# A change to a kernel

A Trainium2 kernel in raw Bass. Each change is traced through the code before it is run; then its result is given, and at the end why.

## The inputs

From the reference program:

~~~python
kernel_name = 'mk_xattn_ffn_d1_seqx_r8_f3c8b1'
~~~

The reference program's inputs, by name, type and shape:

~~~text
x: float32 [64, 64, 256]
ctx_2048: float32 [64, 64, 256]
L0_xattn_Wq: float32 [64, 64]
L0_xattn_bq: float32 [64]
L0_xattn_Wk: float32 [64, 64]
L0_xattn_bk: float32 [64]
L0_xattn_Wv: float32 [64, 64]
L0_xattn_bv: float32 [64]
L0_xattn_Wo: float32 [64, 64]
L0_xattn_bo: float32 [64]
L0_ffn_Wr: float32 [16, 256]
L0_ffn_bias: float32 [16]
L0_ffn_Wg: float32 [16, 256, 128]
L0_ffn_Wu: float32 [16, 256, 128]
L0_ffn_Wd: float32 [16, 128, 256]
L0_ffn_sWg: float32 [256, 128]
L0_ffn_sWu: float32 [256, 128]
L0_ffn_sWd: float32 [128, 256]
~~~

## The kernel

This version passes the check below. Parts that the changes do not touch are left out, as marked.

~~~python
import itertools
from contextlib import ExitStack
import concourse.bass as bass
from concourse import mybir
ALU = mybir.AluOpType
ACT = mybir.ActivationFunctionType
AX = mybir.AxisListType
F32 = mybir.dt.float32
BF16 = mybir.dt.bfloat16
I32 = mybir.dt.int32
class Step:
    def __init__(self, r, i=None, turn=4):
        self.r, self.i, self.turn = r, i, turn
    def batch(self, off=0):
        return self.r + off if self.i is None else self.turn * self.i + (self.r + off)
    def pair(self, off=0):
        h = (self.r + off) // 2
        return h if self.i is None else self.turn // 2 * self.i + h
    def mod(self, n, off=0):
        return (self.r + off) % n
    def odd_pair(self, off=0):
        return (self.r + off) // 2 % 2
    def value(self, per_batch, add):
        v = per_batch * self.r + add
        return v if self.i is None else (self.turn * per_batch) * self.i + v
    def pairs(self, off, per=1, add=0):
        v = per * ((self.r + off) // 2) + add
        return v if self.i is None else (self.turn // 2 * per) * self.i + v
    def turns(self, off, n, per, add=0):
        v = per * ((self.r + off) // n) + add
        return v if self.i is None else (self.turn // n * per) * self.i + v
    def has(self, off, n=64):
        return self.i is not None or 0 <= self.r + off < n
def wait(eng, sem, value, most=None):
    if isinstance(value, int):
        if most is not None:
            value = min(value, most)
        if value <= 0:
            return
    eng.wait_ge(sem, value)
def xattn_moe(nc, x, ctx_in, w6, bias6, rope, ident_in, w_router, b_router, w_gu, w_down,
              shared_gu, shared_down, counts, below, out):
    NB, C, T = 64, 64, 256
    P = 128
    H, D = 8, 8
    ORDER = (0, 2, 4, 6, 1, 3, 5, 7)
    NP = NB // 2
    PARTS = 3
    KR = PARTS * PARTS * D
    MROW = 96
    SCALE = float(D) ** -0.5
    EPS = 1e-5
    E, I = 16, 128
    TT = NP
    NS = 79
    SLOT_NUMBERS = 80
    ROW = T + 4
    BIG = 1024.0
    REGION = 4224
    BLANK = E * REGION
    RING = 12
    GROUP = 4
    SIZES = (4,) * 7 + (2, 2)
    GROUPS = len(SIZES)
    W = GROUP * E
    NC = GROUPS * E
    def first_of(g):
        return sum(SIZES[:g])
    def ranked(g, ops):
        return 1 + sum(16 + n for n in SIZES[:g]) + ops
    def placed(g, k):
        return ranked(g, 12 + SIZES[g] + 2 * k + 2)
    EARLY = 28
    SPOTS = ((64, 3), (64, 5), (64, 7), (65, 3), (65, 6), (66, 3), (67, 4), (68, 1), (68, 4), (68, 6), (69, 1), (69, 4),
             (69, 6), (70, 0), (70, 2), (70, 4), (70, 6), *((71, k) for k in range(8)), *((72, k) for k in range(6)))
    def slots_for(g):
        return (2 * P * first_of(g + 1) + E * (P - 1)) // P
    LATE_COPY = 28
    PLACED = [(8 * g + 17, 6) for g in range(6)] + [(62, 6), (66, 4), (69, 2)]
    slots = nc.dram_tensor("slots", (BLANK + P, ROW), F32, kind="Internal").ap()
    results = nc.dram_tensor("results", (2 * TT * P, T), F32, kind="Internal").ap()
    SLOTS = PARTS + 2 * PARTS - 1
    WIDE = 62
    scratch = nc.dram_tensor("parts", (NP, SLOTS, P, T), BF16, kind="Internal").ap()
    with ExitStack() as stack:
        def sb(name, shape, dt=F32):
            return stack.enter_context(nc.sbuf_tensor(name, shape, dt))
        def psum(name):
            return stack.enter_context(nc.psum_tensor(name, [P, 512], F32))
        def sem(name):
            return stack.enter_context(nc.semaphore(name))
        X = sb("X", [P, NP, T])
# ... lines 93 to 95 left out
        bias = sb("bias", [P, 6])
        w_qk = sb("w_qk", [P, 2, P])
        by_dim = sb("by_dim", [P, P])
        bias_qk = sb("bias_qk", [P, 4])
        turned = sb("turned", [P, T])
        beff = sb("beff", [P, 1])
        tab = sb("tab", [P, 2, T])
# ... lines 103 to 112 left out
        rc, rs, qk, rest = [work[:, i] for i in range(4)]
        parts_sb = sb("parts_sb", [P, 2 * 2 * PARTS * T], BF16)
        parts = parts_sb[:].rearrange("p (n s k t) -> p n s k t", n=2, s=2, k=PARTS)
        QK = sb("QK", [P, 8, H, T], BF16)
        Q = [QK[:, i] for i in range(4)]
        K = [QK[:, 4 + i] for i in range(4)]
        M = sb("M", [P, 2, 2 * H])
# ... lines 120 to 122 left out
        V = [wide[:, 1024 * i:1024 * i + 1024].rearrange("p (s b h e) -> p s b h e", s=2, b=2, h=H) for i in range(2)]
        Pr = [sb(f"Pr{i}", [P, 2 * T]) for i in range(H)]
        Vcols = [wide[:, 1024 * i:1024 * i + 1024] for i in range(2)]
        O = sb("O", [P, T])
        rden = sb("rden", [P, 16])
        On = [sb(f"On{i}", [P, 2, P]) for i in range(2)]
        OT = sb("OT", [P, T])
# ... lines 130 to 146 left out
        LG = sb("LG", [P, TT * E])
        route_sb = sb("route_sb", [P, 6, W])
        CU = sb("CU", [P, GROUPS + 1, W])
# ... lines 150 to 155 left out
        total, n_new, le, use = [sb(name, [P, NC]) for name in ("total", "n_new", "le", "use")]
# ... lines 157 to 178 left out
        bank_b = psum("bank_b")
        def bank_of_scores(r, k):
            return (bank_st + bank_s)[(H * (r - WIDE) + k) % 5] if r >= WIDE else bank_st[k % 2]
# ... lines 182 to 184 left out
        S_BANK = (taken[:H], taken[H:])
        S_BACK = [[next(d for d in range(1, 9) if taken[H * m + k - d] == taken[H * m + k]) for k in range(H)]
# ... lines 187 to 207 left out
        s_rc1 = sem("s_rc1")
        s_xn = sem("s_xn")
        s_proj = sem("s_proj")
        s_vp = sem("s_vp")
        s_rope = sem("s_rope")
        s_dim = sem("s_dim")
        s_bias = sem("s_bias")
        s_wqk = sem("s_wqk")
        s_turn = sem("s_turn")
        s_qk = sem("s_qk")
        s_p1 = sem("s_p1")
        s_r1 = sem("s_r1")
        s_p2 = sem("s_p2")
        s_pt = sem("s_pt")
        s_S = sem("s_S")
        s_red = sem("s_red")
        s_hi = sem("s_hi")
        s_msp = sem("s_msp")
        s_TM = sem("s_TM")
# ... lines 227 to 236 left out
        s_BTe = sem("s_BTe")
# ... lines 238 to 291 left out
        FIRST, LAST = -8, 73
        DRAIN = 64
        LOOP = None
        def steps(eng, step, first=FIRST, loop=LOOP, last=LAST, turn=4):
            for b in range(first, loop[0] if loop else last):
                step(Step(b, None, turn))
            if not loop:
                return
            with eng.Fori(loop[0] // turn, loop[1] // turn) as i:
                for r in range(turn):
                    step(Step(r, i, turn))
            for b in range(loop[1], last):
                step(Step(b, None, turn))
        def implied(eng, at, sem_, value):
            if at.r < 16 or at.r >= NS:
                wait(eng, sem_, value)
        SWAP_APART = 1
        LN1 = (0, 1, 2, 4, 8, 14, 20, 26, 32)
        BY_ROOT = 3
        SCALED = {1: 3, 5: 4, 7: 5, 9: 6, 11: 7}
        BATCHES, NORMED = {-3: (0, 1), -2: ()}, {-6: (0, 1), -4: ()}
        PAD = 64
        MINUS = -1.0058441162109375
        Qf, Kf = [q.bitcast(F32) for q in Q], [k.bitcast(F32) for k in K]
        STORES = {}
# ... lines 317 to 328 left out
        def held_by_stores(r):
            return sum(any(what == "store" for what, *_ in STORES[q]) for q in STORES if q <= r)
        def shared_tile(at, k):
            return SPOTS.index((at.r, k)) if (at.r, k) in SPOTS else -1
        def fill_rows(half, engine):
            _, rows = nc.values_load_multi_w_load_instructions(
                fill_at[0:1, E // 2 * half:E // 2 * (half + 1)], engines=[engine], min_val=0, max_val=BLANK - P,
                skip_runtime_bounds_check_because="a region's first row and a count of at most 4096")
            return rows
        def apart(eng):
            eng.wait_ge(s_w, 32)
        def write_parts(eng, pair, qk_, again=0):
            to = scratch[pair].rearrange("s p t -> p s t")
            own = parts[:, pair % 2, qk_]
            slot = PARTS * (qk_ + again)
            eng.dma_start(to[:, slot:slot + PARTS - again],
                          own[:, 0:PARTS - again, :]).then_inc(s_ptw[2 * (pair % 2) + qk_], 16)
        def read_parts(eng, dst, batch, qk_):
            g = scratch[batch // 2]
            rows = [[2 * H * T, PARTS * D], [P * T * qk_, PARTS], [1, H * T]]
            eng.dma_start(dst[0:KR].rearrange("r h t -> r (h t)"),
                          bass.AP(tensor=g.tensor, offset=g.offset + PARTS * P * T * qk_ + batch % 2 * H * T,
                                  ap=rows)).then_inc(s_stk[batch % 4], 16)
# ... lines 352 to 354 left out
            def load_x(g):
                sp.dma_start(X[:, 4 * g:4 * g + 4, :],
                             x.rearrange("(n p) t -> p n t", p=P)[:, 4 * g:4 * g + 4, :]).then_inc(s_x[g], 16)
# ... lines 358 to 366 left out
            def alone(sem_, value):
                wait(sp, sem_, known(value))
            def known(index):
                if not isinstance(index, int):
                    sp.compute_val(index)
                return index
            def load(dst, sems, at, off, pair):
                p = at.odd_pair(off)
                sp.dma_start(dst[:, p:p + 1, :].rearrange("p a t -> p (a t)"),
                             ctx_in.rearrange("(n p) t -> n p t", p=P)[bass.ds(pair, 1), :, :]
                             .rearrange("n p t -> (n p) t")).then_inc(sems[p], 16)
            def route_tables(r):
                if r == 2:
                    sp.dma_start(wr[:], w_router.rearrange("(c p) i -> p c i", p=P)).then_inc(s_wr, 16)
                    sp.dma_start(br[:], b_router).then_inc(s_wr, 16)
                else:
                    sp.dma_start(cnt[:], counts).then_inc(s_wr, 16)
                    sp.dma_start(low[:], below).then_inc(s_wr, 16)
            def weights(n):
                e = 4 * n
                if n == 2:
                    sp.wait_ge(s_blank, 2)
                    sp.dma_start(slots[BLANK:BLANK + P, :], blank).then_inc(s_fill, 16)
                sp.dma_start(wd[:, e:e + 4, :], w_down[e:e + 4].rearrange("e p t -> p e t")).then_inc(s_wx, 16)
            def late_weights():
                for n in range(4):
                    sp.wait_ge(s_ptw[n], (16, 32)[n % 2] * NP // 2)
                sp.dma_start(sgu, shared_gu.rearrange("(c p) i -> p c i", p=P)).then_inc(s_late, 16)
                sp.dma_start(sd, shared_down).then_inc(s_late, 16)
            def expert_weights():
                sp.wait_ge(s_ST, H * NB)
                for e in range(0, E, 4):
                    for c in range(2):
                        sp.dma_start(wgu[:, e:e + 4, c, :],
                                     w_gu.rearrange("e (c p) i -> p e c i", p=P)[:, e:e + 4, c, :]).then_inc(s_gu, 16)
# ... lines 402 to 456 left out
            def feed(at):
                if at.has(0, NS):
                    read = known(at.value(1, -7))
                    row = early[at.r] if at.i is None and at.r < 8 else nc.values_load(first_row[0:1, bass.ds(at.batch(), 1)], engines=[mybir.EngineType.SP],
                                         min_val=0, max_val=BLANK,
                                         skip_runtime_bounds_check_because="at most the blank tile's row by its minimum")
                    alone(s_idc, read)
                    sp.dma_start(xg[:, at.mod(8), :], slots[bass.ds(row, P), :]).then_inc(s_xg[at.mod(8)], 16)
# ... lines 465 to 488 left out
            def put_out(g):
                first, end = first_of(g), first_of(g + 1)
                sp.wait_ge(s_comb, end)
                sp.dma_start(out.rearrange("(n p) t -> p n t", p=P)[:, first:end], X[:, first:end, :]).then_inc(s_o[g % 2], 16)
# ... lines 493 to 508 left out
        def _(pool):
# ... lines 510 to 513 left out
            for n, (piece, fill) in enumerate(pieces):
                wait(pool, s_zero, n)
                nc.gpsimd.memset(piece, fill).then_inc(s_zero, 1)
            pool.wait_ge(s_zero, len(pieces))
            nc.gpsimd.memset(blank, 0.0).then_inc(s_blank, 1)
            pool.wait_ge(s_blank, 1)
            nc.gpsimd.iota(blank[:, T:T + 1].bitcast(mybir.dt.int32), pattern=[[0, 1]], base=2 * TT * P,
                           channel_multiplier=1).then_inc(s_blank, 1)
            pool.wait_ge(s_blank, 2)
            nc.gpsimd.memset(ring[:, :, T + 1:ROW], 0.0).then_inc(s_id, 1)
            nc.gpsimd.iota(tile_no[:, 0:1].bitcast(I32), pattern=[[0, 1]], base=0,
                           channel_multiplier=1).then_inc(s_const, 1)
            numbered = [1]
            def scales(n):
# ... lines 528 to 537 left out
                nc.gpsimd.tensor_tensor(shift1[:, first:end], mv1[:, first:end, 0], rstd1[:, first:end],
                                        ALU.mult).then_inc(s_ln1, 1)
                pool.wait_ge(s_ln1, k + 3)
                nc.gpsimd.tensor_tensor(shift1[:, first:end], newton[:, 2:3].to_broadcast([P, end - first]),
                                        shift1[:, first:end], ALU.subtract).then_inc(s_rstd1, 1)
            def number(g, k):
                first = GROUP * g % RING
                if GROUP * g < LATE_COPY:
                    wait(pool, (s_second, s_first)[k], 16 * GROUP * (g - 2 if k == 0 else g + 1))
                else:
                    first = (first + GROUP * k) % RING
                    wait(pool, s_second, 16 * GROUP * (g - 2 + k))
                nc.gpsimd.iota(ring[:, first:first + GROUP, T:T + 1].bitcast(I32), pattern=[[1, GROUP], [0, 1]],
                               base=TT * P * k + GROUP * P * g, channel_multiplier=GROUP).then_inc(s_id, 1)
                numbered[0] += 1
                pool.wait_ge(s_id, numbered[0])
            def scatter(g, k, first, end):
                pool.wait_ge(s_rt, placed(g, k))
                if k == 1 and first >= LATE_COPY:
                    pool.wait_ge(s_xc, (end - LATE_COPY) // 2)
                for n in range(first, end):
                    row = (n + GROUP * k if n >= LATE_COPY else n) % RING
                    pool.indirect_dma_start(
                        out=slots, out_offset=bass.IndirectOffsetOnAxis(ap=slot[:, k, n:n + 1], axis=0),
                        in_=ring[:, row, :], in_offset=None).then_inc((s_first, s_second)[k], 16)
            def split_maxima(at):
                c = at.mod(2)
                wait(pool, s_red, at.value(8, 24))
                wait(pool, s_TM, at.value(1, 1))
                nc.gpsimd.tensor_tensor(Mb[:, c, 0, :], M[:, c, :], newton[:, 2:3].to_broadcast([P, 2 * H]),
                                        ALU.subtract).then_inc(s_hi, 1)
                wait(pool, s_hi, at.value(1, 3))
                nc.gpsimd.tensor_tensor(Mb[:, c, 1, :], M[:, c, :], Mb[:, c, 0, :],
                                        ALU.subtract).then_inc(s_msp, 1)
            def step(at):
                if at.r % 2 == 0 and at.has(-4):
                    p = at.odd_pair(-4)
                    y, t = vv[:, p, 3:4], newton[:, 0:1]
                    if at.pair(-4) % GROUP == 0:
                        wait(pool, s_second, 16 * (at.pair(-4) - RING + GROUP))
                    wait(pool, s_guess, at.pairs(-4, add=1))
                    nc.gpsimd.tensor_tensor(y, vv[:, p, 0:1], newton[:, 1:2], ALU.pow).then_inc(s_nw, 1)
                    wait(pool, s_nw, at.pairs(-4, 3, 1))
                    nc.gpsimd.tensor_tensor(t, mv2[:, p, 0:1], y, ALU.mult).then_inc(s_nw, 1)
                    wait(pool, s_nw, at.pairs(-4, 3, 2))
                    nc.gpsimd.tensor_tensor(vv[:, p, 0:1], newton[:, 2:3], t, ALU.subtract).then_inc(s_nw, 1)
                if at.r in SCALED:
                    scales(SCALED[at.r])
                for what, g, k, first, end in STORES.get(at.r, ()):
                    if what == "number":
                        number(g, k)
                    else:
                        scatter(g, k, first, end)
                if at.r in STORES and at.r < DRAIN:
                    nc.gpsimd.memset(stored, 0.0).then_inc(s_stored, 1)
                if at.r == -2:
                    split_maxima(at)
                if at.has(6) and at.r >= -4:
                    p, h = at.odd_pair(6), at.mod(2)
                    wait(pool, s_rope, at.value(1, 7))
                    wait(pool, s_pt, at.value(1, 5))
                    nc.gpsimd.tensor_tensor(qk[:, h], rc[:, h], rs[:, h], ALU.add).then_inc(s_qk, 1)
                    wait(pool, s_ptw[at.mod(4, 6)], at.turns(6, 4, 32 if h else 16))
                    nc.gpsimd.tensor_tensor(parts[:, p, h, 0, :], rc[:, h], rs[:, h], ALU.add).then_inc(s_p1, 1)
                    wait(pool, s_p1, at.value(1, 7))
                    nc.gpsimd.tensor_tensor(rest[:, h], qk[:, h], parts[:, p, h, 0, :], ALU.subtract).then_inc(s_r1, 1)
                if at.has(2) and at.r != -2:
                    split_maxima(at)
                if at.has(6) and at.r >= -4:
                    p, h = at.odd_pair(6), at.mod(2)
# ... lines 608 to 616 left out
            def put(at):
                if at.has(-4, NS):
                    wait(pool, s_ye, at.value(1, -3))
                    pool.indirect_dma_start(
                        out=results, out_offset=bass.IndirectOffsetOnAxis(
                            ap=ids_out[:, at.mod(8, -4):at.mod(8, -4) + 1], axis=0),
                        in_=ys[at.mod(8, -4)], in_offset=None,
                        bounds_check=2 * TT * P - 1, oob_is_err=False).then_inc(s_put[at.mod(8, -4)], 16)
            steps(pool, put, 0, None, NS + 4)
        @block.scalar
        def _(act):
            def root(n):
                first, end = LN1[n:n + 2]
                act.wait_ge(s_mv1, end)
                nc.scalar.activation(std1[:, first:end], mv1[:, first:end, 1], ACT.Sqrt, bias=eps[:, 0:1]).then_inc(s_std1, 1)
            def copy_pad(i):
                act.wait_ge(s_pad, 3)
                nc.scalar.activation(Kf[i][PAD:P], Kf[0][PAD:P], ACT.Copy).then_inc(s_padc, 1)
            def swap(at, half):
                bank = bank_a if at.r == -5 else bank_b
                wait(act, s_proj, at.value(1, 7))
                wait(act, s_rope, at.value(1, 6))
                nc.scalar.activation(turned[C * half:C * half + C], bank[C - C * half:P - C * half, 0:T],
                                     ACT.Copy).then_inc(s_turn, 1)
            for b in range(2):
                act.dma_start(by_dim[C * b:C * b + C],
                              ident_in.rearrange("(d b h) c -> b d (h c)", d=D, b=2)[b]).then_inc(s_dim, 16)
            root(0)
            def shared_silu(n):
                wait(act, s_sa, n - 1)
                wait(act, s_sg, n + 1)
                nc.scalar.activation(sg[:, n % 2, 0:I], up_bank[n % 2][:, 0:I], ACT.Silu).then_inc(s_ssi, 1)
            def step(at):
# ... lines 650 to 657 left out
                for k in range(H):
# ... lines 659 to 668 left out
                    for pair in NORMED.get(at.r, (at.pair(6),) if at.r % 2 == 0 and at.has(6) else ()) if k == 1 else ():
# ... lines 670 to 673 left out
                        if pair > 1:
                            wait(act, s_proj, at.value(1, 3))
                        if pair > 1:
                            apart(act)
                        nc.scalar.activation(xn[:, p, :], X[:, bass.ds(pair, 1), :].rearrange("p a t -> p (a t)"),
                                             ACT.Identity, scale=rstd1[:, bass.ds(pair, 1)],
                                             bias=shift1[:, bass.ds(pair, 1)]).then_inc(s_xn, 1)
                    if k == 6 and at.r % 2 == 0 and at.has(-4):
                        p = at.odd_pair(-4)
                        wait(act, s_nw, at.pairs(-4, 3, 3))
                        wait(act, s_second, 16 * (at.pair(-4) // GROUP * GROUP - RING + GROUP))
                        apart(act)
                        nc.scalar.activation(ring[:, at.pair(-4) % RING, 0:T], X[:, bass.ds(at.pair(-4), 1), :].rearrange("p a t -> p (a t)"),
                                             ACT.Identity, scale=vv[:, p, 3:4], bias=vv[:, p, 0:1]).then_inc(s_xs, 1)
                    if k == 7 and at.r in (65, 66):
                        first = (LATE_COPY + 2 * (at.r - 65)) % RING
                        act.wait_ge(s_id, 16)
                        act.wait_ge(s_xs, first + 26)
                        nc.scalar.activation(ring[:, first + GROUP:first + GROUP + 2, 0:T],
                                             ring[:, first:first + 2, 0:T], ACT.Copy).then_inc(s_xc, 1)
                    if k == 2 and at.has(1):
                        m = at.mod(2, 1)
                        wait(act, s_TM, at.value(1, 2))
                        wait(act, s_mr[m], at.turns(1, 2, 16))
                        nc.scalar.activation(Mt[:, m, :], bank_a[:].bitcast(BF16)[0:4 * H, 0:P], ACT.Copy).then_inc(s_tme, 1)
                    if k == 2 and at.has(-1):
                        wait(act, s_PV, at.value(2, 0))
                        wait(act, s_T1, at.value(1, -1))
                        nc.scalar.activation(O[:], bank_o[:, 0:T], ACT.Copy).then_inc(s_Oe, 1)
                    if k == 0 and at.r % 2 == 1 and at.has(1):
                        wait(act, s_vp, at.pairs(1, add=1))
                        wait(act, s_PV, at.pairs(1, 4, -4))
                        nc.scalar.activation(
                            V[at.odd_pair(1)][:].rearrange("p s b h e -> p (s b h) e")[:, :, 0:D],
                            bank_a[:].rearrange("p (g e) -> p g e", e=D)[:, 0:32, :], ACT.Copy).then_inc(s_Ve, 1)
                    if k == 7 and at.r % 2 == 0 and at.has(-2):
                        wait(act, s_BT, at.pairs(-2, add=1))
                        wait(act, s_WO, at.pairs(-2))
                        nc.scalar.activation(OT[:], bank_b[:, 0:T], ACT.Copy).then_inc(s_BTe, 1)
                    if k == 0 and at.r % 2 == 0 and at.has(-6):
                        wait(act, s_xt, at.pairs(-6, add=1))
                        nc.scalar.activation(xT_all[:, at.pair(-6)], bank_b[:, 0:2 * P].rearrange("p (c n) -> p c n", c=2),
                                             ACT.Copy).then_inc(s_xte, 1)
                    n = shared_tile(at, k)
                    if 0 <= n < EARLY:
# ... lines 719 to 724 left out
            def tile(at, n, base):
                if at.has(0, n) and at.r >= 2:
                    implied(act, at, s_g, at.value(1, base - 1))
                    wait(act, s_t, at.value(1, base + 1))
                    nc.scalar.activation(xTs[at.mod(2)][:], tile_bank[at.mod(2)][:, 0:2 * P]
                                         .rearrange("p (c n) -> p c n", c=2), ACT.Copy).then_inc(s_te, 1)
                if at.has(-3, n):
                    if at.i is None and at.r == 3:
# ... lines 733 to 735 left out
                    nc.scalar.activation(aT[at.mod(2, -3)][:, 0:P], mid_bank[at.mod(2, -3)][:, 0:P],
                                         ACT.Copy).then_inc(s_he, 1)
                if at.has(-1, n):
                    if at.i is None and at.r == 1:
# ... lines 740 to 749 left out
        def _(dve):
# ... lines 751 to 755 left out
            def stats(first, end):
                for p in range(first, end + 1):
                    if p < end:
                        if p % 4 == 0 or p == first:
                            dve.wait_ge((s_x0, s_x1)[p] if p < 2 else s_x[p // 4], 16)
                        wait(dve, s_mv1, p - 1)
                        nc.vector.bn_stats(st1[:, p % 2, :], X[:, p, :]).then_inc(s_st1, 1)
                    if p > first:
                        dve.wait_ge(s_st1, p)
                        nc.vector.bn_aggr(mv1[:, p - 1, :], st1[:, (p - 1) % 2, :]).then_inc(s_mv1, 1)
            def scales(n):
                first, end = LN1[n:n + 2]
                dve.wait_ge(s_std1, n + 1)
                nc.vector.reciprocal(rstd1[:, first:end], std1[:, first:end]).then_inc(s_rc1, 1)
                dve.wait_ge(s_rc1, n + 1)
                nc.vector.scalar_tensor_tensor(shift1[:, first:end], mv1[:, first:end, 0], -1.0,
                                               rstd1[:, first:end], ALU.mult, ALU.mult).then_inc(s_rstd1, 1)
            stats(0, 1)
            scales(0)
# ... lines 775 to 777 left out
                                      w[:, 2 * n, :].rearrange("p (b d h) -> p d b h", b=2, d=D)).then_inc(s_wqk, 1)
            stats(1, 2)
            scales(1)
            for n in range(1, 3):
                nc.vector.memset(*pads[n]).then_inc(s_pad, 1)
            dve.wait_ge(s_w, 32)
            def split(h):
                first, second, third = (parts[:, 0, h, n, :] for n in range(3))
                dve.wait_ge(s_rope, h + 1)
                nc.vector.tensor_tensor(qk[:, h], rc[:, h], rs[:, h], ALU.add).then_inc(s_qk, 1)
                nc.vector.tensor_tensor(first, rc[:, h], rs[:, h], ALU.add).then_inc(s_p1, 1)
                dve.wait_ge(s_qk, h + 1)
                dve.wait_ge(s_p1, h + 1)
                nc.vector.tensor_tensor(second, qk[:, h], first, ALU.subtract).then_inc(s_p2, 1)
                nc.vector.tensor_tensor(rest[:, h], qk[:, h], first, ALU.subtract).then_inc(s_r1, 1)
                dve.wait_ge(s_p2, h + 1)
                dve.wait_ge(s_r1, h + 1)
                nc.vector.tensor_tensor(third, rest[:, h], second, ALU.subtract).then_inc(s_pt, 1)
            done = [ranked(GROUPS, 0)]
            def then(ins):
                done[0] += 1
                ins.then_inc(s_rt, 1)
                dve.wait_ge(s_rt, done[0])
            def by_expert(t):
                return t[:].rearrange("p (n e) -> p n e", e=E)
            def over_experts(v, n=TT):
                return v.rearrange("p (n o) -> p n o", o=1).to_broadcast([P, n, E])
            def numbers(size):
                return cnt[:, 0:E].rearrange("p (o e) -> p o e", o=1).to_broadcast([P, size, E])
            def by_group(v):
                return v.rearrange("p (g e) -> p g e", e=E)
            def in_groups(v):
                return v.rearrange("p (o e) -> p o e", o=1).to_broadcast([P, GROUPS, E])
            def constants():
                nc.vector.memset(ones, 1.0)
                nc.vector.memset(n_f[:, 0:E], 0.0)
                nc.vector.memset(end[:, 0:1], 0.0)
                nc.vector.memset(at_row[:, NC:NC + 1], float(BLANK))
                nc.vector.memset(by_group(slope[:, 0])[:, :, 0:E - 1], 1.0)
                nc.vector.memset(by_group(slope[:, 0])[:, :, E - 1:E], 1.0 - E)
                nc.vector.memset(CU[:, 0, 0:E], 0.0).then_inc(s_const, 1)
                nc.vector.tensor_scalar(base, cnt[:, 0:E], 1024.0, float(REGION), ALU.add, ALU.mult).then_inc(s_const, 1)
                dve.wait_ge(s_const, 3)
                nc.vector.tensor_copy(tile_no[:, 1:2], tile_no[:, 0:1].bitcast(I32))
                nc.vector.tensor_copy(CU[0:1, 0, 0:E], base[0:1]).then_inc(s_rt, 1)
# ... lines 823 to 861 left out
            DUE = {(60, 5): (6, range(0, 2)), (60, 7): (6, range(2, 4)), (61, 1): (6, range(4, 6)),
# ... lines 863 to 868 left out
            SPREAD = {(0, 6): (0,), (0, 7): (1,), (1, 0): (2,), (1, 1): (3,), (1, 6): (4,), (1, 7): (5,),
                      (2, 1): (6,), (2, 6): (7,), (2, 7): (8,), (3, 0): (9,), (3, 1): (10,), (3, 7): (11,),
                      (4, 1): (12,), (4, 6): (13,), (4, 7): (14,), (5, 0): (15,), (5, 7): (16, 17), (6, 0): (18, 19)}
            def due(at, k):
                if (at.r, k) in DUE:
                    return DUE[at.r, k]
                for g in range(6):
                    if (at.r - 12 - 8 * g, k) in SPREAD:
                        return g, SPREAD[at.r - 12 - 8 * g, k]
                return 0, ()
            def shared_products(n, first, end):
                if first <= n - 1 < end:
                    j = n - 1
                    wait(dve, s_sd, j - 1)
                    wait(dve, s_ssi, j + 1)
                    nc.vector.tensor_tensor(aT[j % 2][:, 0:P], sg[:, j % 2, 0:I], up_bank[j % 2][:, I:2 * I],
                                            ALU.mult).then_inc(s_sa, 1)
                if first <= n - 3 < end:
                    j = n - 3
                    wait(dve, s_sd, j + 1)
                    nc.vector.tensor_tensor(X[:, j, :], X[:, j, :], down_bank[j % 2][:, 0:T],
                                            ALU.add).then_inc(s_sx, 1)
# ... lines 891 to 928 left out
            TABLES = {(69, 5): (0, 1, 2, 3), (69, 7): (4, 5, 6), (70, 1): (7, 8, 9), (70, 3): (10, 11, 12)}
            def variance(pair):
                wait(dve, s_mv2, pair + 1)
                nc.vector.tensor_scalar(vv[:, pair % 2, 0:1], mv2[:, pair % 2, 1:2], EPS, None, ALU.add).then_inc(s_guess, 1)
            STATS = {((p - 10) // 2, 4 * (p % 2) + 3): p for p in range(4, NP)}
            def step(at):
                for k in range(H):
                    if at.r % 2 == 1 and at.has(-3) and k == 3:
                        wait(dve, s_x2, at.pairs(-3, add=1))
                    if at.r % 2 == 1 and at.has(-3) and k == 4:
                        wait(dve, s_st2, at.pairs(-3, add=1))
                    if at.has(2):
                        c = at.mod(2)
# ... lines 942 to 947 left out
                    if k == 2 and at.r % 2 == 1 and at.has(-3):
                        pair = at.pair(-3)
                        xp = X[:, bass.ds(pair, 1), :].rearrange("p a t -> p (a t)")
                        wait(dve, s_WO, at.pairs(-3, add=1))
                        nc.vector.scalar_tensor_tensor(xp, bank_b[:, 0:T], beff[:, 0:1], xp,
                                                       ALU.add, ALU.add).then_inc(s_x2, 1)
# ... lines 954 to 962 left out
                    if k == (3 if at.r == DRAIN else 2) and at.r % 2 == 0 and at.has(-6):
                        if at.i is None and at.r == 6:
                            dve.wait_ge(s_wr, 64)
                            constants()
                        wait(dve, s_lg, at.pairs(-6, add=1))
                        apart(dve)
                        nc.vector.tensor_tensor(LG[:, bass.ds(E * at.pair(-6), E)], bank_b[:, 0:E],
                                                br[:], ALU.add).then_inc(s_lge, 1)
                    if k == 5 and at.has(-1):
# ... lines 972 to 979 left out
                        if half == 0:
                            wait(dve, s_BT, at.pairs(-1, add=-1))
                        nc.vector.tensor_tensor(
                            On[at.odd_pair(-1)][:, :, C * half:C * half + C]
                            .rearrange("p a (j g e) -> p a j g e", g=2, e=D), o[:, :, :, :, 0:D],
                            rden[:].rearrange("p (a j g o) -> p a j g o", a=2, g=2, o=1)
                            .to_broadcast([P, 2, H // 2, 2, D]),
                            ALU.mult).then_inc(s_On, 1)
                    if k == 5 and at.has(6):
                        h = at.mod(2)
                        wait(dve, s_turn, at.value(2, 14))
                        wait(dve, s_p1, at.value(1, 5))
                        if at.r == -6:
                            dve.wait_ge(s_bias, 1)
                            nc.vector.tensor_copy(bias_qk[:], bank_o[:, 2:6]).then_inc(s_bias, 1)
                            dve.wait_ge(s_bias, 2)
                        bank = bank_a if at.r == -5 else bank_b
                        nc.vector.scalar_tensor_tensor(rc[:, h, :], bank[:, 0:T], bias_qk[:, 2 * h:2 * h + 1],
                                                       tab[:, 0, :], ALU.add, ALU.mult)
                        nc.vector.scalar_tensor_tensor(rs[:, h, :], turned[:], bias_qk[:, 2 * h + 1:2 * h + 2],
                                                       tab[:, 1, :], ALU.add, ALU.mult).then_inc(s_rope, 1)
                    if (at.r, k) in STATS:
                        stats(STATS[at.r, k], STATS[at.r, k] + 1)
                    n = shared_tile(at, k)
                    shared_products(n, 0, EARLY)
                    g, ops = due(at, k)
                    for n in ops:
                        route(g, n)
                    for t in TABLES.get((at.r, k), ()):
                        tables(t)
# ... lines 1010 to 1012 left out
                    if (at.r, k) == (71, 1):
                        dve.wait_ge(s_PV, 2 * NB)
                        dve.wait_ge(s_BT, NP)
                        nc.vector.tensor_tensor(prob[:, 1, :], m1[:, 1, :], m1[:, 0, :], ALU.subtract)
                        nc.vector.tensor_tensor(by_expert(Lm), by_expert(LG), over_experts(m1[:, 0, :]),
# ... lines 1018 to 1023 left out
                if at.r == -3:
                    dve.wait_ge(s_ident, 16)
                    nc.vector.tensor_copy(ident_b[:], ident[:]).then_inc(s_ident_b, 1)
                    dve.wait_ge(s_bo, 1)
                    nc.vector.tensor_tensor(beff[:], bank_o[:, 0:1], bias[:, 4:5], ALU.add).then_inc(s_beff, 1)
            steps(dve, step)
            def product(at, n, base):
                if at.has(-1, n):
                    implied(dve, at, s_h, at.value(1, base - 2))
                    wait(dve, s_si, at.value(1, base))
                    nc.vector.tensor_tensor(ar[at.mod(2, -1)][:], sg[:, at.mod(2, -1), 0:I],
                                            up_bank[at.mod(2, -1)][:, I:2 * I], ALU.mult).then_inc(s_a, 1)
            def slot_products(at):
                if at.r < 2:
# ... lines 1038 to 1064 left out
            def combine(g, j):
                k, n = j // SIZES[g], j % SIZES[g]
                p = first_of(g) + n
                if j == 0:
                    dve.wait_ge(s_y[g % 3], 32 * (g // 3 + 1))
                    dve.wait_ge(s_sx, first_of(g + 1))
                if k == 1:
                    dve.wait_ge(s_hs, p + 1)
                nc.vector.scalar_tensor_tensor(X[:, p, :], pair_in[:, g % 3, k, n, :], gate[:, k, p:p + 1], X[:, p, :],
                                               ALU.mult, ALU.add).then_inc((s_hs, s_comb)[k], 1)
            def step_of_slots(at):
                slot_products(at)
                if 12 <= at.r < 18:
                    gates(at.r - 12)
                g, j = (at.r - 33) // 8, (at.r - 33) % 8
                if 0 <= g < 6:
                    combine(g, j)
                if at.r >= 80:
                    for j in range(2 * (at.r - 80), 2 * (at.r - 79)):
                        combine(6, j)
# ... lines 1085 to 1094 left out
        def _(pe):
            pe.wait_ge(s_wd, 32)
            def held(at, bank, main):
                for sem_, value, most in ((main,) if at.i is not None else (main, *readers(at, bank))):
                    wait(pe, sem_, value, most)
            def readers(at, bank):
                even = at.r % 2 == 0
                if bank is bank_a:
                    return ((s_tme, at.value(1, 1), NB), (s_On, at.value(1, -1), NB),
                            (s_Ve, at.pairs(0 if even else 1, add=1), NP))
                last, norm = (-4, -8) if even else (-3, -7)
                return ((s_rope, at.value(1, 6), NB), (s_BTe, at.pairs(last, add=1), NP),
                        (s_x2, at.pairs(-4 if even else -5, add=1), NP),
                        (s_xte, at.pairs(norm if even else -7, add=1), NP), (s_lge, at.pairs(norm, add=1), NP))
            def shared_matmuls(n, first, end):
                if first <= n < end:
                    wait(pe, s_sa, n - 1)
                    wait(pe, s_xte, n + 1)
                    for u in range(2):
                        for c in range(2):
                            last = nc.tensor.matmul(up_bank[n % 2][:, I * u:I * u + I], sgu[:, c, I * u:I * u + I],
                                                    xT_all[:, n, c, :], start=(c == 0), stop=(c == 1))
                    last.then_inc(s_sg, 1)
                if first <= n - 2 < end:
                    j = n - 2
                    wait(pe, s_sa, j + 1)
                    wait(pe, s_sx, j - 1)
                    nc.tensor.matmul(down_bank[j % 2][:, 0:T], aT[j % 2][:, 0:P], sd[:],
                                     start=True, stop=True).then_inc(s_sd, 1)
            def values(at, group):
                off = -group
                wait(pe, s_exp, at.value(8, 8 * off + 4 * group + 4))
                if group == 0:
                    wait(pe, s_Ve, at.pairs(0, add=1))
                    wait(pe, s_Oe, at.value(1, 0))
                b = at.mod(2, off)
# ... lines 1131 to 1136 left out
                                                start=(group == 0 and chunk == 0), stop=(group == 1 and chunk == 1))
                last.then_inc(s_PV, 1)
            def step(at):
                even = at.r % 2 == 0
                if at.r == -3:
                    pe.wait_ge(s_rope, 1)
                    nc.tensor.matmul(bank_o[:, 0:1], w[:, 5, :], bias[:, 5:6], start=True, stop=True).then_inc(s_bo, 1)
                if at.r == -2:
                    pe.wait_ge(s_rope, 2)
                if at.r == -1:
                    pe.wait_ge(s_ident_b, 1)
                if at.r == 0:
                    pe.wait_ge(s_beff, 1)
                for k in range(H):
                    if at.has(2):
                        c = at.mod(4, 2)
                        if k == 0:
                            v = 32 * ((at.r + 2) // 4 + 1)
                            wait(pe, s_stk[c], v if at.i is None else 32 * at.i + v)
# ... lines 1156 to 1161 left out
                    if k == 4 and at.has(6):
                        p = at.odd_pair(6)
                        if even:
                            wait(pe, s_xn, at.pairs(6, add=1))
                            held(at, bank_b, (s_lge, at.pairs(-6, add=1), NP))
                        else:
# ... lines 1168 to 1174 left out
                        nc.tensor.matmul(bank[:, 0:T], w_qk[:, 0 if even else 1, :], source[:, p, :],
                                         start=True, stop=True).then_inc(s_proj, 1)
                        if at.r == -6:
                            pe.wait_ge(s_dim, 32)
                            pe.wait_ge(s_w, 32)
                            nc.tensor.matmul(bank_o[:, 2:6], by_dim[:], bias[:, 0:4],
                                             start=True, stop=True).then_inc(s_bias, 1)
                    if at.has(0):
                        c = at.mod(4)
# ... lines 1184 to 1188 left out
                        if (at.r, k) == (WIDE, 2):
                            pe.wait_ge(s_red, H * NB)
                        for s in range(2):
                            last = nc.tensor.matmul(bank_of_scores(at.r, k)[:, T * s:T * s + T],
# ... lines 1193 to 1220 left out
                            wait(pe, s_rt, placed(PLACED.index((at.r - 1, 6)), 1) - 1)
                        for t in range(2):
                            last = nc.tensor.transpose(bank_a[:, P * t:P * t + P], O[:, P * t:P * t + P], ident[:])
                        last.then_inc(s_T1, 1)
                    if k == 6 and at.has(0):
                        values(at, 0)
                    if even and k == 6 and at.has(-2):
                        wait(pe, s_On, at.value(1, 0))
                        held(at, bank_b, (s_rope, at.value(1, 7), NB))
                        if at.i is None:
                            wait(pe, s_lge, at.pairs(-6, add=1))
                        for t in range(2):
                            last = nc.tensor.transpose(bank_b[:, P * t:P * t + P], On[at.odd_pair(-2)][:, t, :], ident[:])
                        last.then_inc(s_BT, 1)
                    if even and k == 7 and at.has(2):
                        p = at.odd_pair(2)
                        wait(pe, s_cv[p], at.turns(2, 4, 16, 16))
                        held(at, bank_a, (s_On, at.value(1, 0), NB))
                        if at.i is None:
                            wait(pe, s_tme, at.value(1, 2))
                        for s in range(2):
                            last = nc.tensor.matmul(bank_a[:, P * s:P * s + P], ctx_v[:, p, P * s:P * s + P],
                                                    w[:, 4, :], start=True, stop=True)
                        last.then_inc(s_vp, 1)
                    if not even and k == 7 and at.has(-5):
                        wait(pe, s_xs, at.pairs(-5, add=1))
                        held(at, bank_b, (s_rope, at.value(1, 7), NB))
                        if at.i is None:
                            wait(pe, s_x2, at.pairs(-3, add=1), NP)
                        for c in range(2):
                            last = nc.tensor.transpose(bank_b[:, P * c:P * c + P],
                                                       ring[:, at.pair(-5) % RING, P * c:P * c + P], ident[:])
                        last.then_inc(s_xt, 1)
                    g = PLACED.index((at.r, k)) if (at.r, k) in PLACED else -1
                    if g >= 0:
                        cols = E * SIZES[g]
                        wait(pe, s_rt, ranked(g, 12 + SIZES[g]))
# ... lines 1258 to 1271 left out
                    if n == 0:
                        pe.wait_ge(s_late, 32)
                        pe.wait_ge(s_exp, H * NB)
                        pe.wait_ge(s_red, H * NB)
                    shared_matmuls(n, 0, EARLY)
            pe.wait_ge(s_zero, 7)
# ... lines 1278 to 1315 left out
            def slot_rows(at):
                wait(pe, s_xg[at.mod(8)], at.turns(0, 8, 16, 16))
                return xg[:, at.mod(8), :]
            def slot_gate_up(at):
                e = expert_of(at, -1)
                if at.i is None:
                    apart(pe)
                return lambda c: wgu[:, bass.ds(e, 1), c, :].rearrange("p a i -> p (a i)")
            def slot_down(at):
                key = (at.i is None, at.r - 4)
                e = expert[key] if key in expert else expert_of(at, -4)
                if at.i is None:
                    apart(pe)
                return wd[:, bass.ds(e, 1), :].rearrange("p a t -> p (a t)")
            def expert_of(at, off):
                e = nc.values_load(owner[0:1, bass.ds(at.batch(off), 1)], engines=[mybir.EngineType.PE],
                                   min_val=0, max_val=E - 1,
                                   skip_runtime_bounds_check_because="a count of experts, at most E - 1 by its minimum")
                expert[(at.i is None, at.r + off)] = e
                return e
# ... lines 1336 to 1341 left out
def kernel(**inputs):
# ... lines 1343 to 1345 left out
    H, D, T = 8, 8, 256
    x = np.ascontiguousarray(np.asarray(inputs["x"]).reshape(4096, T))
    ctx = np.ascontiguousarray(np.asarray(inputs["ctx_2048"]).reshape(4096, T))
    def by_channel(a, turn=0):
        v = np.asarray(a).reshape(H, D, *np.asarray(a).shape[1:])
        return np.roll(v, -turn, axis=1).swapaxes(0, 1).reshape(np.asarray(a).shape)
# ... lines 1352 to 1357 left out
    ang = np.arange(T, dtype=np.float32)[None, :] * np.tile(freq, 2)[:, None]
    sign = np.where(np.arange(D) < D // 2, -1.0, 1.0).astype(np.float32)[:, None]
    one = np.stack([np.cos(ang), np.sin(ang) * sign], axis=1).astype(np.float32)
    rope = np.tile(np.repeat(one, H, axis=0), (2, 1, 1))
    arrays = {"x_dram": x, "ctx_dram": ctx, "w6": np.ascontiguousarray(w6),
              "bias6": np.ascontiguousarray(np.tile(b6, (2, 1))), "rope": np.ascontiguousarray(rope),
              "ident_dram": np.eye(128, dtype=np.float32)}
    m = {n: np.asarray(inputs["L0_ffn_" + n]) for n in ("Wr", "bias", "Wg", "Wu", "Wd", "sWg", "sWu", "sWd")}
    E, P = 16, 128
# ... lines 1367 to 1369 left out
    arrays |= {
        "w_router": np.ascontiguousarray(m["Wr"].T), "b_router": np.tile(m["bias"][None], (P, 1)),
        "w_gu": np.concatenate([m["Wg"], m["Wu"]], axis=2), "w_down": np.ascontiguousarray(m["Wd"]),
        "s_gu": np.concatenate([m["sWg"], m["sWu"]], axis=1), "s_down": np.ascontiguousarray(m["sWd"]),
        "counts": np.tile(counts, (P, 1)), "below": below,
    }
    nc = bacc.Bacc("TRN2", target_bir_lowering=False, num_devices=1)
    args = [nc.dram_tensor(n, a.shape, mybir.dt.from_np(a.dtype), kind="ExternalInput").ap() for n, a in arrays.items()]
    out = nc.dram_tensor("out", (4096, T), F32, kind="ExternalOutput").ap()
# ... lines 1379 to 1382 left out
~~~

## The check

Each version is built for the chip and then run in the instruction-level simulator with its race detector on. The run must end, and the outputs must be finite and agree with the reference within bounds. A version can fail by a data race, a semaphore race, a deadlock, NaN or inf, wrong values, a read of memory that it has not written, or a refusal by the build. The simulator fills memory that was never written with NaN and refuses most reads of bytes that still belong to an earlier tile.

## Change 1, to the kernel above

~~~diff
--- before.py
+++ after.py
@@ -214,6 +214,7 @@
         s_bias = sem("s_bias")
         s_wqk = sem("s_wqk")
         s_turn = sem("s_turn")
+        s_rs = sem("s_rs")
         s_qk = sem("s_qk")
         s_p1 = sem("s_p1")
         s_r1 = sem("s_r1")
@@ -594,7 +595,11 @@
                     split_maxima(at)
                 if at.has(6) and at.r >= -4:
                     p, h = at.odd_pair(6), at.mod(2)
+                    wait(pool, s_turn, at.value(2, 14))
+                    wait(pool, s_p1, at.value(1, 5))
+                    nc.gpsimd.tensor_tensor(rs[:, h], turned[:], tab[:, 1, :], ALU.mult).then_inc(s_rs, 1)
                     wait(pool, s_rope, at.value(1, 7))
+                    wait(pool, s_rs, at.value(1, 7))
                     wait(pool, s_pt, at.value(1, 5))
                     nc.gpsimd.tensor_tensor(qk[:, h], rc[:, h], rs[:, h], ALU.add).then_inc(s_qk, 1)
                     wait(pool, s_ptw[at.mod(4, 6)], at.turns(6, 4, 32 if h else 16))
@@ -635,9 +640,13 @@
             def swap(at, half):
                 bank = bank_a if at.r == -5 else bank_b
                 wait(act, s_proj, at.value(1, 7))
-                wait(act, s_rope, at.value(1, 6))
-                nc.scalar.activation(turned[C * half:C * half + C], bank[C - C * half:P - C * half, 0:T],
-                                     ACT.Copy).then_inc(s_turn, 1)
+                wait(act, s_rs, at.value(1, 6))
+                if at.r == -6:
+                    act.wait_ge(s_bias, 2)
+                own = slice(C * half, C * half + C)
+                h = at.mod(2)
+                nc.scalar.activation(turned[own], bank[C - C * half:P - C * half, 0:T], ACT.Identity,
+                                     bias=bias_qk[own, 2 * h + 1:2 * h + 2]).then_inc(s_turn, 1)
             for b in range(2):
                 act.dma_start(by_dim[C * b:C * b + C],
                               ident_in.rearrange("(d b h) c -> b d (h c)", d=D, b=2)[b]).then_inc(s_dim, 16)
@@ -784,6 +793,7 @@
             def split(h):
                 first, second, third = (parts[:, 0, h, n, :] for n in range(3))
                 dve.wait_ge(s_rope, h + 1)
+                dve.wait_ge(s_rs, h + 1)
                 nc.vector.tensor_tensor(qk[:, h], rc[:, h], rs[:, h], ALU.add).then_inc(s_qk, 1)
                 nc.vector.tensor_tensor(first, rc[:, h], rs[:, h], ALU.add).then_inc(s_p1, 1)
                 dve.wait_ge(s_qk, h + 1)
@@ -987,7 +997,7 @@
                             ALU.mult).then_inc(s_On, 1)
                     if k == 5 and at.has(6):
                         h = at.mod(2)
-                        wait(dve, s_turn, at.value(2, 14))
+                        wait(dve, s_proj, at.value(1, 7))
                         wait(dve, s_p1, at.value(1, 5))
                         if at.r == -6:
                             dve.wait_ge(s_bias, 1)
@@ -995,9 +1005,10 @@
                             dve.wait_ge(s_bias, 2)
                         bank = bank_a if at.r == -5 else bank_b
                         nc.vector.scalar_tensor_tensor(rc[:, h, :], bank[:, 0:T], bias_qk[:, 2 * h:2 * h + 1],
-                                                       tab[:, 0, :], ALU.add, ALU.mult)
-                        nc.vector.scalar_tensor_tensor(rs[:, h, :], turned[:], bias_qk[:, 2 * h + 1:2 * h + 2],
-                                                       tab[:, 1, :], ALU.add, ALU.mult).then_inc(s_rope, 1)
+                                                       tab[:, 0, :], ALU.add, ALU.mult).then_inc(s_rope, 1)
+                        if at.r < -4:
+                            wait(dve, s_turn, at.value(2, 14))
+                            nc.vector.tensor_tensor(rs[:, h, :], turned[:], tab[:, 1, :], ALU.mult).then_inc(s_rs, 1)
                     if (at.r, k) in STATS:
                         stats(STATS[at.r, k], STATS[at.r, k] + 1)
                     n = shared_tile(at, k)
@@ -1103,7 +1114,7 @@
                     return ((s_tme, at.value(1, 1), NB), (s_On, at.value(1, -1), NB),
                             (s_Ve, at.pairs(0 if even else 1, add=1), NP))
                 last, norm = (-4, -8) if even else (-3, -7)
-                return ((s_rope, at.value(1, 6), NB), (s_BTe, at.pairs(last, add=1), NP),
+                return ((s_rope, at.value(1, 6), NB), (s_turn, at.value(2, 12), 2 * NB), (s_BTe, at.pairs(last, add=1), NP),
                         (s_x2, at.pairs(-4 if even else -5, add=1), NP),
                         (s_xte, at.pairs(norm if even else -7, add=1), NP), (s_lge, at.pairs(norm, add=1), NP))
             def shared_matmuls(n, first, end):
@@ -1143,6 +1154,7 @@
                     nc.tensor.matmul(bank_o[:, 0:1], w[:, 5, :], bias[:, 5:6], start=True, stop=True).then_inc(s_bo, 1)
                 if at.r == -2:
                     pe.wait_ge(s_rope, 2)
+                    pe.wait_ge(s_turn, 4)
                 if at.r == -1:
                     pe.wait_ge(s_ident_b, 1)
                 if at.r == 0:
@@ -1227,6 +1239,7 @@
                     if even and k == 6 and at.has(-2):
                         wait(pe, s_On, at.value(1, 0))
                         held(at, bank_b, (s_rope, at.value(1, 7), NB))
+                        wait(pe, s_turn, at.value(2, 14), 2 * NB)
                         if at.i is None:
                             wait(pe, s_lge, at.pairs(-6, add=1))
                         for t in range(2):
@@ -1245,6 +1258,7 @@
                     if not even and k == 7 and at.has(-5):
                         wait(pe, s_xs, at.pairs(-5, add=1))
                         held(at, bank_b, (s_rope, at.value(1, 7), NB))
+                        wait(pe, s_turn, at.value(2, 14), 2 * NB)
                         if at.i is None:
                             wait(pe, s_x2, at.pairs(-3, add=1), NP)
                         for c in range(2):
~~~

### Trace

1. The hunks, in order.
 - A new semaphore `s_rs`.
 - Pool computes `rs[:, h]` from `turned` and `tab` from r = -4 on, before its `s_rope`, `s_rs` and `s_pt` waits.
 - ACT's `swap` waits on `s_rs` instead of `s_rope`, waits for `s_bias` 2 at r = -6, and adds `bias_qk` through Identity.
 - DVE's `split` also waits on `s_rs`.
 - DVE's rope block waits on `s_proj` instead of `s_turn`. `rc` carries `s_rope`, and DVE makes `rs` only for r < -4.
 - PE's bank_b readers gain `s_turn` at `value(2, 12)`.
 - PE waits `s_turn` 4 at r = -2.
 - PE's two bank_b transposes gain `s_turn` at `value(2, 14)`, capped at 128.

2. Counts. `s_turn` rises by two per batch step, so it is 2(r+7) after step r: 2 at r = -6, 6 at -4, 14 at 0, 128 at 57. `s_rope` and `s_rs` are r+7 after step r: 1 at -6, 3 at -4, 64 at 57. `s_rs` values 1 and 2 come from DVE (`if at.r < -4`). Values 3 to 64 come from Pool (`at.r >= -4`). The two guards meet without gap or overlap.

3. Could DVE and Pool increments of `s_rs` mix? Pool's first, at r = -4, waits `s_turn` 6. ACT's swap at -4 waits `s_rs` >= 2 before raising 5 and 6. Both DVE increments therefore precede Pool's first, so no wait is ambiguous.

4. Is `turned` overwritten too early? `wait(act, s_rs, at.value(1, 6))` asks 1 at r = -5, 3 at -3 and 63 at 57. Each is the completion of the multiply of the previous step, which is the only reader. Pool's read waits for both halves. This closes.

5. Is `rs[:, h]` overwritten while being read? At r, Pool waits `s_p1` >= r+5, the first-part add of r-2, which used the same h. The `qk` add was issued earlier on Pool, and each Q7 core works through its share in order on the same partitions. At r = -4 the value is 1, from `split(0)`, whose `qk` add stands before it in DVE's queue. Pool's reads of the new `rs` wait `s_rs` r+7, the completion of its own multiply.

6. Who supplies `tab` and `bias_qk`? Pool reads `tab` after `s_turn` 6, which follows `s_rs` 2 and so DVE's reads of `tab`. ACT reads `bias_qk` after `s_bias` 2, which only the DVE copy can bring after PE's 1. Column `2 * h + 1` is the one the removed DVE line used. The bias partitions are those of the output and the input comes from the other half. That keeps the former value (swapped element plus own-row bias). The printed lines show no rule that rejects it.

7. First-trip deadlock at r = -6? DVE waits `s_proj` 1 and `s_bias` 1, copies, and raises 2. ACT then swaps and raises `s_turn` to 2, and DVE multiplies. PE's bias matmul waits only on DMAs. No cycle.

8. Does Pool now block ACT in a ring? Swap at r needs Pool's `rs` at r-1. At r-1 = -2 Pool first does `split_maxima`, needing `s_red` 8. DVE's rope at -2 no longer waits on ACT, and at -1 it asks `s_p1` 4, the add of -3. PE's projection at -1 asks `s_turn` 10, the swap at -2. None of these needs the swap at -1. For the scatters, `SPREAD` ends at step 8g+18, k = 0. PE's new wait that a Pool stall at step q can hold comes at step q+1, k = 6. The exact `STORES` rows are left out, but a scatter at 8g+17 or later still finds its DVE work earlier. No cycle appears in the printed lines.

9. Is a bank rewritten before ACT has read it?
 - bank_a is used at r = -5. PE waits `s_rope` 2 and `s_turn` 4 at the head of r = -2, before the first `ctx_v` product there.
 - bank_b at r = -4 asks `s_rope` 2 and `s_turn` 4, and at r = 10 asks 16 and 32, the end of step 9.
 - The On transpose at r = 10 asks 34, that of step 10; the ring transpose at r = 11 asks 36.
 - Past r = 57 the cap of 128 equals the total.
 The held call for odd projections is partly left out. PE writes against both readers close where printed.

10. What ordered the two readers of the projection bank with each other? Before, DVE had `wait(dve, s_turn, at.value(2, 14))`, so both ACT halves had finished reading `bank` before DVE read `bank[:, 0:T]`. Now DVE has `wait(dve, s_proj, at.value(1, 7))` and ACT has `wait(act, s_proj, at.value(1, 7))`. Does any other line order the same step's reads?

11. At r = -6, ACT waits `s_bias` 2 but the `rc` read of bank_b comes after that copy in DVE's queue. The semaphore covers the copy, not the `rc` read, so the two reads may overlap there too. At r = -5 both read bank_a after `s_proj` 2. ACT's other wait is `s_rs` 1, the previous step, and DVE's `s_p1` 0 does not wait. At r = 10 both read bank_b after `s_proj` 17. ACT also has `s_rs` 16, the multiply of step 9, and DVE has `s_p1` 15, the add of step 8. No wait links swap(10) with rope(10) in either direction.

12. Do they touch the same bank and quadrants? ACT reads partitions 64-127 for half 0 and 0-63 for half 1, columns 0:256. DVE reads all 128 partitions of the same columns. Each ACT half shares two quadrants with DVE. The Trainium skill's PSUM page says that any two of TensorE, ScalarE and VectorE on one bank and quadrant at once raise a collision, ScalarE reads against VectorE reads included, with wrong data for the readers. Both are released by the same PE increment and each streams 256 columns, so overlap is the normal schedule.

13. Does the dropped `s_turn` wait on DVE expose anything else? DVE's projection wait brings in PE's `s_turn` at `value(2, 12)` on the even path, so DVE trails ACT by at most one step. `vv` of one parity is read by ACT at k = 6 of step 2p+4. PE's ring transpose at 2p+5 waits `s_xs`, before the next same-parity variance is due. No second fault follows from printed lines.

14. Weighing. Counts, overwrites and progress close. The one open item is two engines reading one PSUM bank in the same quadrants with nothing between them, first possible at r = -6 or -5 and repeated through batch 63. It moves no bytes, so a checker that looks only at pairs with a write would let it through; that is the main doubt. The forecast is a PSUM bank conflict between `swap` and the `rc` instruction.

Verdict before the run: it fails with a data race (chance of passing: 45 in 100).

### Result

The version failed with a data race.

~~~text
PsumBankConflict: PSUM bank conflict (core 0): Activation READ(bank_b) and the earlier DVE READ(bank_b) both use PSUM bank 7, partitions 64-95, and nothing orders them: the earlier instruction is DVE instruction #18 and engine Activation is only synchronized with DVE instructions through #17.
Prior Instruction I-6976 : DVE TensorScalarPtr wait:S[s_bias]>=2 out=[dt.float32@work_set:[[2048, 128], [1, 256]]] in=[dt.float32@bank_b_set:[[512, 128], [1, 256]], dt.float32@bias_qk_set:[[4, 128], [1, 1]], dt.float32@tab_set:[[512, 128], [1, 256]]] op0=AluOpType.add reverse0=False op1=AluOpType.mult reverse1=False apply_transpose=False is_tensor_scalar_addr=False is_scalar_tensor_tensor=True is_tensor_tensor_scan=False negate_second_output=False  update:S[s_rope]++1
Current Instruction I-3910 : ACT Activation wait:S[s_bias]>=2 out=[dt.float32@turned_set:[[256, 64], [1, 256]]] in=[dt.float32@bank_b_set+32768:[[512, 64], [1, 256]], dt.float32@bias_qk_set+1:[[4, 64], [1, 1]], 1, 0] func=ActivationFunctionType.Identity  update:S[s_turn]++1
~~~

## Trying a fix

Steps 10 to 12 found it: at r = -6 DVE instruction #18, the `rc` read, and `swap` share bank 7, partitions 64-95; `s_bias` covers only #17. DVE must wait for both halves before `rc`, but after the `bias_qk` copy that ACT awaits, or both stall.

~~~diff
--- before.py
+++ after.py
@@ -1005,8 +1005,8 @@
                             dve.wait_ge(s_bias, 2)
                         bank = bank_a if at.r == -5 else bank_b
+                        wait(dve, s_turn, at.value(2, 14))
                         nc.vector.scalar_tensor_tensor(rc[:, h, :], bank[:, 0:T], bias_qk[:, 2 * h:2 * h + 1],
                                                        tab[:, 0, :], ALU.add, ALU.mult).then_inc(s_rope, 1)
                         if at.r < -4:
-                            wait(dve, s_turn, at.value(2, 14))
                             nc.vector.tensor_tensor(rs[:, h, :], turned[:], tab[:, 1, :], ALU.mult).then_inc(s_rs, 1)
                     if (at.r, k) in STATS:
~~~

Each `rc` read now follows both `swap` reads of its step, so the two engines never share the bank unordered. The new risk is a ring: DVE at r waits for `swap`, which waits for the `rs` multiply of r-1 on Pool, behind any scatter there. By `SPREAD`, scatters from 8g+17 on need DVE work no later than 8g+18, k = 0, before that wait. The left-out `STORES` rows keep some doubt. Chance of passing: 83 in 100.

The patched version passed the check.

The pass confirms that ordering `rc` after both `swap` halves removes the conflict and that the forecast's ring does not deadlock; the patched version was not run on a chip. The patch cures the fault. It gives up the overlap of `rc` with the same step's `swap`. Since `s_rope` now follows `s_turn`, PE's added `s_turn` waits look redundant. The try's "DVE must wait" is too strict: ACT waiting before `swap` for `s_rope` of its own step would order the pair too, which was not run.

## Why change 1 failed

The Trainium skill's PSUM page gives the deciding rule: two engines on one bank and quadrant must be ordered, reads against reads included. Before the change, `wait(dve, s_turn, at.value(2, 14))` kept DVE behind both ACT halves. On a chip, overlapping reads would be expected to raise the collision error and mostly return wrong data; this kernel was not run there.

The trace in hindsight. Steps 10 to 12 decided it, and the cause named is the reported one. Step 12 is false for the reported pair: "Both are released by the same PE increment". At r = -6 both instructions wait on `s_bias` 2, raised by DVE's own copy. The doubt in step 14, whether a read-read pair is reported, is settled, and "r = -6 or -5" resolves to -6. Step 8 rested on the left-out `STORES` rows; the patched version ended even with DVE waiting on ACT again, so no ring closes there. Step 9 rested in part on the left-out odd projection; the patched version passes, but there `s_rope` already brings in `s_turn`, so PE's own `s_turn` waits were not tested alone. Step 13 has the direction wrong in "DVE trails ACT by at most one step": the wait it cites puts DVE's rope block after the `swap` of the step before, so it is ACT that may trail by one step. The patch gives DVE its `s_turn` wait back, so step 13's claim of no second fault was not tested.

To carry over. When a wait is removed because its consumer no longer needs the data, check whether it also kept two engines off one PSUM bank and quadrant, even if both only read. A wait on a neighbouring instruction's semaphore orders only up to that instruction.
